# Pre-norm causal SiLU attention with gating, then top-2 mixture of experts

A Trainium2 kernel in Tile, and a series of changes to it. Each change is traced through the code, then its result is given.

For each of four batches and two 512-row blocks, `attend` yields units whose score matmuls go to the `sc` tile in PSUM; VectorE and ScalarE turn them into SiLU weights in `w`, and the next unit's turn emits `weigh`, which accumulates into the single `av` bank. After every unit `slot()` spends a budget of `SLOT` on pieces from three generator lanes: `closing` runs `finish`, `before` runs `prepare`, and `after` runs `fold` and `experts`. A piece marked `LATER` must be its lane's first in a call, and at most 0.5 of unused budget carries over. After the loads and the first setup, everything is emitted inside `tc.manual_schedule()`, so the generators' order is the order on each engine, while Tile supplies the semaphores and tile slots. `fold` multiplies each expert's two matrices into `wfold`, and `finish` leaves the attention residual in `x2`, which `experts` normalizes, routes and adds to its output.

## The reference

~~~python
import numpy as np
import jax
import jax.numpy as jnp
def _softmax(x, axis=-1):
    return jax.nn.softmax(x, axis=axis)
def _gelu(x):
    return jax.nn.gelu(x, approximate=True)
def _silu(x):
    return jax.nn.silu(x)
def _sigmoid(x):
    return jax.nn.sigmoid(x)
def _layernorm(x, axis=-1, eps=1e-05):
    m = jnp.mean(x, axis=axis, keepdims=True)
    v = jnp.var(x, axis=axis, keepdims=True)
    return (x - m) / jnp.sqrt(v + eps)
def _scatter_add(tgt, idx, src, axis=0):
    return tgt.at[idx].add(src)
def _segment_sum(src, seg, n):
    return jax.ops.segment_sum(src, seg, n)
kernel_name = 'mk_seq_preln_d1_jaxref_r8_1a4176'
def setup_inputs(seed: int=0):
    np.random.seed(seed)
    _w = jnp.asarray
    def _L0_attn_setup():
        import jax, jax.numpy as jnp
        import numpy as np
        NUM_HEADS = 8
        MAXLEN = 256
        NEG = -4294967295.0
        def silu(x):
            return x * jax.nn.sigmoid(x)
        key = jax.random.key(seed)
        ks = jax.random.split(key, 6)
        B, S, D = (4, 256, 128)
        std = 0.02
        return {'x': jax.random.normal(ks[0], (B, S, D), jnp.float32), 'Wq': jax.random.normal(ks[1], (D, D), jnp.float32) * std, 'Wk': jax.random.normal(ks[2], (D, D), jnp.float32) * std, 'Wv': jax.random.normal(ks[3], (D, D), jnp.float32) * std, 'Wu': jax.random.normal(ks[4], (D, D), jnp.float32) * std, 'rel_bias': jax.random.normal(ks[5], (2 * MAXLEN - 1, NUM_HEADS), jnp.float32) * std}
    _L0_attn_in = _L0_attn_setup()
    def _L0_ffn_setup():
        import jax, jax.numpy as jnp
        import numpy as np
        D_MODEL = 128
        HIDDEN = 512
        NUM_EXPERTS = 8
        TOP_K = 2
        key = jax.random.key(seed)
        k_x, k_g, k_in, k_out = jax.random.split(key, 4)
        bound_in = 1.0 / HIDDEN
        bound_out = 1.0 / D_MODEL
        x = jax.random.normal(k_x, (2, 256, D_MODEL), dtype=jnp.float32)
        w_gate = jax.random.uniform(k_g, (NUM_EXPERTS, D_MODEL), dtype=jnp.float32, minval=-D_MODEL ** (-0.5), maxval=D_MODEL ** (-0.5))
        w_in = jax.random.uniform(k_in, (NUM_EXPERTS, HIDDEN, D_MODEL), dtype=jnp.float32, minval=-bound_in, maxval=bound_in)
        w_out = jax.random.uniform(k_out, (NUM_EXPERTS, D_MODEL, HIDDEN), dtype=jnp.float32, minval=-bound_out, maxval=bound_out)
        return {'x': x, 'w_gate': w_gate, 'w_in': w_in, 'w_out': w_out}
    _L0_ffn_in = _L0_ffn_setup()
    _d = {'L0_attn_x': _L0_attn_in['x'], 'L0_attn_Wq': _L0_attn_in['Wq'], 'L0_attn_Wk': _L0_attn_in['Wk'], 'L0_attn_Wv': _L0_attn_in['Wv'], 'L0_attn_Wu': _L0_attn_in['Wu'], 'L0_attn_rel_bias': _L0_attn_in['rel_bias'], 'L0_ffn_w_gate': _L0_ffn_in['w_gate'], 'L0_ffn_w_in': _L0_ffn_in['w_in'], 'L0_ffn_w_out': _L0_ffn_in['w_out']}
    _x0 = _d['L0_attn_x']
    _d['L0_attn_x'] = jax.random.normal(jax.random.fold_in(jax.random.key(seed), 1), (4, 1024, 128), dtype=_x0.dtype)
    del _x0
    return _d
def reference(L0_attn_x, L0_attn_Wq, L0_attn_Wk, L0_attn_Wv, L0_attn_Wu, L0_attn_rel_bias, L0_ffn_w_gate, L0_ffn_w_in, L0_ffn_w_out):
    def _L0_attn_ref(x, Wq, Wk, Wv, Wu, rel_bias):
        import jax, jax.numpy as jnp
        import numpy as np
        NUM_HEADS = 8
        MAXLEN = 256
        NEG = -4294967295.0
        def silu(x):
            return x * jax.nn.sigmoid(x)
        B, S, D = x.shape
        H = NUM_HEADS
        hd = D // H
        Q = (x @ Wq).reshape(B, S, H, hd).transpose(0, 2, 1, 3)
        K = (x @ Wk).reshape(B, S, H, hd).transpose(0, 2, 1, 3)
        V = (x @ Wv).reshape(B, S, H, hd).transpose(0, 2, 1, 3)
        U = x @ Wu
        Q, K, V = (silu(Q), silu(K), silu(V))
        scores = jnp.einsum('bhsd,bhtd->bhst', Q, K)
        pos = jnp.arange(S)
        rel_idx = pos[:, None] - pos[None, :] + MAXLEN - 1
        bias = rel_bias[rel_idx]
        scores = scores + bias.transpose(2, 0, 1)[None]
        scores = scores / jnp.sqrt(jnp.asarray(hd, jnp.float32))
        causal = jnp.tril(jnp.ones((S, S), jnp.float32))
        scores = jnp.where(causal[None, None] == 0, NEG, scores)
        key_mask = jnp.sign(jnp.abs(K).sum(-1))
        scores = jnp.where(key_mask[:, :, None, :] == 0, NEG, scores)
        weights = silu(scores)
        attn = jnp.einsum('bhst,bhtd->bhsd', weights, V)
        attn = attn.transpose(0, 2, 1, 3).reshape(B, S, D)
        return attn * silu(U)
    def _L0_ffn_ref(x, w_gate, w_in, w_out):
        import jax, jax.numpy as jnp
        import numpy as np
        D_MODEL = 128
        HIDDEN = 512
        NUM_EXPERTS = 8
        TOP_K = 2
        B, S, D = x.shape
        E = w_in.shape[0]
        xt = x.reshape(-1, D)
        logits = (xt @ w_gate.T).astype(jnp.float32)
        top_logits, top_idx = jax.lax.top_k(logits, TOP_K)
        top_gates = jax.nn.softmax(top_logits, axis=-1).astype(x.dtype)
        gates = (jax.nn.one_hot(top_idx, E, dtype=x.dtype) * top_gates[..., None]).sum(axis=1)
        y = jnp.zeros_like(xt)
        for e in range(E):
            h = xt @ w_in[e].T
            y = y + gates[:, e:e + 1] * (h @ w_out[e].T)
        return y.reshape(B, S, D)
    x = L0_attn_x
    x = x + _L0_attn_ref(_layernorm(x, axis=-1), L0_attn_Wq, L0_attn_Wk, L0_attn_Wv, L0_attn_Wu, L0_attn_rel_bias)
    x = x + _L0_ffn_ref(_layernorm(x, axis=-1), L0_ffn_w_gate, L0_ffn_w_in, L0_ffn_w_out)
    return x
_drawn_inputs = setup_inputs
def setup_inputs(seed=0):
    import zlib
    import numpy as np
    out = dict(_drawn_inputs(seed))
    spreads = {}
    factors = {'L0_attn_Wq': 8.0,
     'L0_attn_Wk': 8.0,
     'L0_attn_Wv': 8.0,
     'L0_attn_Wu': 8.0,
     'L0_attn_rel_bias': 8.0,
     'L0_ffn_w_gate': 200.0,
     'L0_ffn_w_in': 200.0,
     'L0_ffn_w_out': 200.0}
    for name, (base, spread) in spreads.items():
        noise = np.random.default_rng([zlib.crc32(name.encode()), seed]).standard_normal(out[name].shape)
        drawn = base * np.exp(spread * noise) if base else spread * noise
        out[name] = jnp.asarray(drawn.astype(out[name].dtype))
    for name, factor in factors.items():
        out[name] = (out[name] * factor).astype(out[name].dtype)
    return out
~~~

## The kernel

This version passes the check below.

~~~python
from contextlib import ExitStack
import concourse.bass as bass
import concourse.tile as tile
from concourse import mybir
from concourse.masks import make_identity
from concourse._compat import with_exitstack
F32 = mybir.dt.float32
BF16 = mybir.dt.bfloat16
AF = mybir.ActivationFunctionType
ALU = mybir.AluOpType
AX = mybir.AxisListType
PSUM = bass.MemoryType.PSUM
DRAM = bass.MemoryType.DRAM
P = 128
H = 8
HD = 16
NQ = 4
MAXLEN = 256
NEAR = 384
TAB = 512
SB = 512
TPB = SB // P
E = 8
HID = 512
EPS = 1e-5
NEG = -4294967295.0
SCALE = 1.0 / HD**0.5
OFF = -3.0e38
EULER = 2.718281828459045
@with_exitstack
def preln_silu_attention_moe(
    ctx: ExitStack,
    tc: tile.TileContext,
    x: bass.AP,
    wq: bass.AP,
    wk: bass.AP,
    wv: bass.AP,
    wu: bass.AP,
    rel_biasT: bass.AP,
    w_gateT: bass.AP,
    w_in: bass.AP,
    w_outT: bass.AP,
    out: bass.AP,
):
    nc = tc.nc
    B, S, D = x.shape
    NR = rel_biasT.shape[1]
    NT = S // P
    NB = S // SB
    NC = HID // P
    cpool = ctx.enter_context(tc.tile_pool(name="cpool", bufs=1))
    xpool = ctx.enter_context(tc.tile_pool(name="xpool", bufs=B))
    bpool = ctx.enter_context(tc.tile_pool(name="bpool", bufs=2))
    wpool = ctx.enter_context(tc.tile_pool(name="wpool", bufs=3))
    spool = ctx.enter_context(tc.tile_pool(name="spool", bufs=2))
    wload = ctx.enter_context(tc.tile_pool(name="wload", bufs=2))
    dpool = ctx.enter_context(tc.tile_pool(name="dram", bufs=1, space=DRAM))
    ps_s = ctx.enter_context(tc.tile_pool(name="ps_s", bufs=1, space=PSUM))
    ps_a = ctx.enter_context(tc.tile_pool(name="ps_a", bufs=1, space=PSUM))
    ps_m = ctx.enter_context(tc.tile_pool(name="ps_m", bufs=3, space=PSUM))
    def misc():
        return ps_m.tile([P, SB], F32, tag="misc", name="misc")
    xs = [xpool.tile([P, NT, D], F32, tag="x", name=f"x{b}") for b in range(B)]
    def load_x(b, blk):
        t0 = blk * TPB
        nc.sync.dma_start(
            xs[b][:, t0 : t0 + TPB, :],
            x[b, blk * SB : (blk + 1) * SB, :].rearrange("(i p) d -> p i d", p=P),
        )
    NPAD = MAXLEN - 1 + TAB
    rb = cpool.tile([H, NPAD], F32, tag="rb", name="rb")
    nc.sync.dma_start(rb[:, NPAD - NR :], rel_biasT)
    load_x(0, 0)
    wcat = cpool.tile([P, 4, D], F32, tag="wcat", name="wcat")
    for i, w in ((1, wk), (0, wq), (2, wv), (3, wu)):
        nc.scalar.dma_start(wcat[:, i, :], w)
    nc.vector.tensor_copy(
        rb[:, : NPAD - NR], rb[:, NPAD - NR : NPAD - NR + 1].to_broadcast([H, NPAD - NR])
    )
    ext = dpool.tile([H, NPAD], F32, tag="ext", name="ext")
    nc.sync.dma_start(ext[:, :], rb)
    load_x(0, 1)
    near = cpool.tile([P, 2, NQ, TAB], F32, tag="near", name="near")
    for par in range(2):
        nc.sync.dma_start(
            near[:, par, :, :],
            bass.AP(
                ext.tensor, ext.offset + par * NPAD, [[1, P], [2 * NPAD, NQ], [1, TAB]]
            ),
        )
    cfar = cpool.tile([P, H], F32, tag="cfar", name="cfar")
    nc.scalar.dma_start(
        cfar, bass.AP(rel_biasT.tensor, rel_biasT.offset, [[0, P], [NR, H]])
    )
    def near_of(k0, par, d0, n):
        a = near[:, par, k0, TAB - 1 - d0 : TAB - d0]
        return bass.AP(a.tensor, a.offset, [list(a.ap[0]), [TAB, 2], [-1, n]])
    wgT = cpool.tile([P, E], F32, tag="wgT", name="wgT")
    nc.scalar.dma_start(wgT, w_gateT)
    experts_in = []
    for e0 in range(0, E, 2):
        if e0 in (0, 4):
            load_x(1, e0 // 4)
        both = []
        for tag, w in (("w_in", w_in), ("w_out", w_outT)):
            t = wload.tile([P, 2, NC, D], F32, tag=tag, name=f"{tag}_{e0}")
            nc.sync.dma_start(t, w[e0 : e0 + 2].rearrange("e (c p) d -> p e c d", p=P))
            both.append(t)
        experts_in.append(both)
    for n in range(2 * NB, B * NB):
        load_x(n // NB, n % NB)
    ident = cpool.tile([P, P], F32, tag="ident", name="ident")
    make_identity(nc, ident)
    mhalf = cpool.tile([P, TPB], F32, tag="mhalf", name="mhalf")
    nc.gpsimd.memset(mhalf, -0.5)
    wk2 = cpool.tile([P, 2, D], F32, tag="wk2", name="wk2")
    nc.vector.memset(wk2, 0.0)
    for par in range(2):
        nc.vector.tensor_copy(
            wk2[:, par, :].rearrange("p (k q c) -> p k q c", k=NQ, q=2)[:, :, par, :],
            wcat[:, 1, :].rearrange("p (k q c) -> p k q c", k=NQ, q=2)[:, :, par, :],
        )
    vps = [cpool.tile([P, NT, 2, NQ, 2, HD], F32, tag=f"vp{i}", name=f"vp{i}") for i in range(2)]
    euler = cpool.tile([P, NT], F32, tag="euler", name="euler")
    ones8 = cpool.tile([P, H], BF16, tag="ones8", name="ones8")
    rank = cpool.tile([P, NT, E], F32, tag="rank", name="rank")
    def constants():
        nc.vector.memset(vps[0], 0.0)
        nc.vector.tensor_scalar(cfar, cfar, SCALE, None, ALU.mult)
        nc.gpsimd.memset(ones8, 1.0)
        nc.gpsimd.affine_select(
            out=ones8, in_=ones8, compare_op=ALU.is_ge, fill=0.0,
            base=0, pattern=[[-HD, H]], channel_multiplier=1,
        )
        nc.gpsimd.affine_select(
            out=ones8, in_=ones8, compare_op=ALU.is_ge, fill=0.0,
            base=HD - 1, pattern=[[HD, H]], channel_multiplier=-1,
        )
        for par in range(2):
            diag = near[:, par, :, TAB - P :]
            nc.gpsimd.affine_select(
                out=diag, in_=diag, compare_op=ALU.is_ge, fill=NEG,
                base=P - 1, pattern=[[0, NQ], [-1, P]], channel_multiplier=-1,
            )
        nc.gpsimd.memset(euler, EULER)
        nc.gpsimd.iota(
            rank, pattern=[[0, NT], [-1, E]], base=E, channel_multiplier=0,
            allow_small_or_imprecise_dtypes=True,
        )
        nc.vector.memset(vps[1], 0.0)
    wfold = cpool.tile([P, E, D], F32, tag="wfold", name="wfold")
    LATER = True
    def fold():
        for e0, both in zip(range(0, E, 2), experts_in):
            for e in range(2):
                yield 0.9, not LATER
                pt = misc()
                for c in range(NC):
                    nc.tensor.matmul(
                        pt[:, :D], both[0][:, e, c, :], both[1][:, e, c, :],
                        start=(c == 0), stop=(c == NC - 1),
                    )
                nc.scalar.copy(wfold[:, e0 + e, :], pt[:, :D])
    def layernorm_T(src, dst, copy):
        yield 0.0, LATER
        st = spool.tile([P, TPB, 3], F32, tag="st", name="st")
        for i in range(0, TPB, 2):
            nc.vector.bn_stats(
                st[:, i : i + 2, :].rearrange("p i s -> p (i s)"),
                src[:, i : i + 2, :].rearrange("p i d -> p d i"),
            )
        rs = spool.tile([P, TPB], F32, tag="rs", name="rs")
        nc.vector.tensor_scalar(rs, st[:, :, 2], 1.0 / D, EPS, ALU.mult, ALU.add)
        nm = spool.tile([P, TPB], F32, tag="nm", name="nm")
        nc.vector.tensor_scalar(nm, st[:, :, 1], -1.0, None, ALU.mult)
        rstd = spool.tile([P, TPB], F32, tag="rstd", name="rstd")
        nc.gpsimd.tensor_tensor(rstd, rs, mhalf, ALU.pow)
        xn = spool.tile([P, TPB, D], F32, tag="xn", name="xn")
        for i in range(TPB):
            nc.gpsimd.tensor_scalar(
                xn[:, i, :], src[:, i, :], nm[:, i : i + 1], rstd[:, i : i + 1],
                ALU.add, ALU.mult,
            )
        yield 0.0, LATER
        yield 0.45, LATER
        pt = misc()
        for i in range(TPB):
            nc.tensor.transpose(pt[:, i * P : (i + 1) * P], xn[:, i, :], ident)
        copy(dst, pt)
    batches = {}
    def prepare(b, blk):
        if blk == 0:
            batches[b] = {
                "qT": bpool.tile([P, S], F32, tag="qT", name=f"qT{b}"),
                "kT": bpool.tile([P, 2, S], F32, tag="kT", name=f"kT{b}"),
                "vu": bpool.tile([P, NT, 2 * D], F32, tag="vu", name=f"vu{b}"),
                "x2": bpool.tile([P, NT, D], F32, tag="x2", name=f"x2{b}"),
                "vp": vps[b % 2],
            }
        qT, kT, vu, vp = (batches[b][n] for n in ("qT", "kT", "vu", "vp"))
        t0 = blk * TPB
        s0 = blk * SB
        xnT = spool.tile([P, SB], F32, tag="xnT", name="xnT")
        yield from layernorm_T(xs[b][:, t0 : t0 + TPB, :], xnT, nc.scalar.copy)
        for par in range(2):
            yield 0.86, par == 0
            pt = misc()
            nc.tensor.matmul(pt, wk2[:, par, :], xnT, start=True, stop=True)
            nc.scalar.activation(kT[:, par, s0 : s0 + SB], pt, AF.Silu)
        yield 0.86, not LATER
        pt = misc()
        nc.tensor.matmul(pt, wcat[:, 0, :], xnT, start=True, stop=True)
        nc.scalar.activation(qT[:, s0 : s0 + SB], pt, AF.Silu)
        nz = spool.tile([P, 2, SB], BF16, tag="nz", name="nz")
        nc.vector.tensor_scalar(nz, kT[:, :, s0 : s0 + SB], 0.0, None, ALU.not_equal)
        for i0 in range(0, TPB, 2):
            yield 0.9, i0 == 0
            pt = misc()
            for i in range(i0, i0 + 2):
                nc.tensor.matmul(
                    pt[:, (i - i0) * 2 * D : (i - i0 + 1) * 2 * D],
                    xnT[:, i * P : (i + 1) * P],
                    wcat[:, 2:, :].rearrange("p w d -> p (w d)"),
                    start=True, stop=True,
                )
            nc.scalar.activation(
                vu[:, t0 + i0 : t0 + i0 + 2, :].rearrange("p i d -> p (i d)"), pt, AF.Silu
            )
        yield 0.6, LATER
        pt = misc()
        for i in range(TPB):
            for par in range(2):
                nc.tensor.matmul(
                    pt[:, i * H : (i + 1) * H], nz[:, par, i * P : (i + 1) * P], ones8,
                    start=(par == 0), stop=(par == 1),
                )
        kmask = spool.tile([P, TPB, H], F32, tag="kmask", name="kmask")
        nc.vector.tensor_scalar(
            kmask.rearrange("p i h -> p (i h)"), pt[:, : TPB * H], 0.0, None, ALU.not_equal
        )
        for par in range(2):
            nc.gpsimd.tensor_tensor(
                vp[:, t0 : t0 + TPB, par, :, par, :],
                vu[:, t0 : t0 + TPB, :D].rearrange("p i (k q c) -> p i k q c", k=NQ, q=2)[
                    :, :, :, par, :
                ],
                kmask.rearrange("p i (k q) -> p i k q", q=2)[:, :, :, par]
                .unsqueeze(3)
                .to_broadcast([P, TPB, NQ, HD]),
                ALU.mult,
            )
    def attend(b, blk):
        qT, kT, vp = (batches[b][n] for n in ("qT", "kT", "vp"))
        q0 = blk * SB
        acc = ps_a.tile([P, SB], F32, tag="av", name="av")
        batches[b]["acc", blk] = acc
        jd = blk * TPB
        units = []
        for par in range(2):
            units += [[(par, j)] for j in range(jd + 1)]
            units.append([(par, jd + 1), (par, jd + 3)])
        units.append([(0, jd + 2), (1, jd + 2)])
        last = units[-1][-1]
        def scores(unit):
            ps = ps_s.tile([P, NQ, SB], F32, tag="sc", name="sc")
            w = wpool.tile([P, NQ, SB], F32, tag="w", name="w")
            parts = []
            c = 0
            for par, j in unit:
                lo = max(q0, j * P)
                n = q0 + SB - lo
                d0 = lo - j * P
                for k in range(NQ):
                    nc.tensor.matmul(
                        ps[:, k, c : c + n],
                        kT[k * 32 : (k + 1) * 32, par, j * P : (j + 1) * P],
                        qT[k * 32 : (k + 1) * 32, lo : lo + n],
                        start=True, stop=True,
                    )
                nn = n if d0 == 0 else max(0, min(n, NEAR - d0))
                parts.append((par, j, c, n, d0, nn))
                c += n
            for k0 in range(0, NQ, 2):
                c1 = 0
                for par, j, c, n, d0, nn in parts:
                    if nn:
                        nc.vector.tensor_tensor(
                            w[:, k0 : k0 + 2, c : c + nn],
                            ps[:, k0 : k0 + 2, c : c + nn],
                            near_of(k0, par, d0, nn),
                            ALU.add,
                        )
                        c1 = c + nn
                if c1:
                    nc.scalar.activation(
                        w[:, k0 : k0 + 2, :c1], w[:, k0 : k0 + 2, :c1], AF.Silu, scale=SCALE
                    )
                for par, j, c, n, d0, nn in parts:
                    if nn < n:
                        for k in range(k0, k0 + 2):
                            h = 2 * k + par
                            nc.scalar.activation(
                                w[:, k, c + nn : c + n], ps[:, k, c + nn : c + n], AF.Silu,
                                bias=cfar[:, h : h + 1], scale=SCALE,
                            )
            return parts, w
        def weigh(parts, w):
            for par, j, c, n, _, _ in parts:
                for k in range(NQ):
                    nc.tensor.matmul(
                        acc[k * 32 : (k + 1) * 32, SB - n :],
                        vp[:, j, par, k, :, :].rearrange("p q c -> p (q c)"),
                        w[:, k, c : c + n],
                        start=((par, j) == (0, 0)), stop=((par, j) == last),
                    )
        return units, scores, weigh
    def finish(b, blk, then=None):
        vu, x2, acc = (batches[b][n] for n in ("vu", "x2", ("acc", blk)))
        t0 = blk * TPB
        yield 0.0, not LATER
        av_sb = spool.tile([P, SB], F32, tag="av_sb", name="av_sb")
        nc.scalar.copy(av_sb, acc)
        yield 0.45, LATER
        pt = misc()
        for i in range(TPB):
            nc.tensor.transpose(pt[:, i * P : (i + 1) * P], av_sb[:, i * P : (i + 1) * P], ident)
        at = spool.tile([P, TPB, D], F32, tag="at", name="at")
        nc.vector.tensor_tensor(
            at, pt.rearrange("p (i d) -> p i d", d=D), vu[:, t0 : t0 + TPB, D:], ALU.mult
        )
        nc.gpsimd.tensor_tensor(
            x2[:, t0 : t0 + TPB, :], at, xs[b][:, t0 : t0 + TPB, :], ALU.add
        )
        if then:
            after.add(then)
    def experts(b, blks):
        x2 = batches[b]["x2"]
        n = len(blks) * TPB
        lg = spool.tile([P, NT, E], F32, tag="lg", name="lg")
        xT = []
        for k, blk in enumerate(blks):
            xT.append(spool.tile([P, SB], F32, tag=f"x2T{k}", name="x2T"))
            yield from layernorm_T(
                x2[:, blk * TPB : (blk + 1) * TPB, :], xT[k], nc.vector.tensor_copy
            )
            yield 0.9, LATER
            pt = misc()
            for i in range(TPB):
                nc.tensor.matmul(
                    pt[:, i * E : (i + 1) * E], xT[k][:, i * P : (i + 1) * P], wgT,
                    start=True, stop=True,
                )
            nc.vector.tensor_copy(
                lg[:, k * TPB : (k + 1) * TPB, :].rearrange("p i e -> p (i e)"),
                pt[:, : TPB * E],
            )
        def small(tag):
            return spool.tile([P, NT], F32, tag=tag, name=tag)[:, :n]
        def eight(tag):
            return spool.tile([P, NT, E], F32, tag=tag, name=tag)[:, :n, :]
        def wide(t):
            return t.unsqueeze(2).to_broadcast([P, n, E])
        lg = lg[:, :n, :]
        def first_of_largest(v, k):
            m = small(f"m{k}")
            nc.vector.tensor_reduce(m, v, AX.X, ALU.max)
            oh = eight(f"oh{k}")
            nc.vector.tensor_tensor(oh, v, wide(m), ALU.is_equal)
            nc.vector.tensor_tensor(oh, oh, rank[:, :n, :], ALU.mult)
            top = small(f"top{k}")
            nc.vector.tensor_reduce(top, oh, AX.X, ALU.max)
            nc.vector.tensor_tensor(oh, oh, wide(top), ALU.is_equal)
            return m, oh
        yield 0.0, LATER
        m1, oh1 = first_of_largest(lg, 1)
        yield 0.0, LATER
        rest = eight("rest")
        nc.vector.scalar_tensor_tensor(rest, oh1, OFF, lg, ALU.mult, ALU.add)
        m2, oh2 = first_of_largest(rest, 2)
        d = small("d")
        nc.vector.tensor_tensor(d, m2, m1, ALU.subtract)
        ex = small("ex")
        nc.gpsimd.tensor_tensor(ex, euler[:, :n], d, ALU.pow)
        yield 0.0, LATER
        yield 0.0, LATER
        den = small("den")
        nc.vector.tensor_scalar(den, ex, 1.0, None, ALU.add)
        g1 = small("g1")
        nc.vector.reciprocal(g1, den)
        g2 = small("g2")
        nc.vector.tensor_tensor(g2, ex, g1, ALU.mult)
        nc.vector.tensor_tensor(oh1, oh1, wide(g1), ALU.mult)
        nc.vector.tensor_tensor(oh2, oh2, wide(g2), ALU.mult)
        gates = eight("gates")
        nc.vector.tensor_tensor(gates, oh1, oh2, ALU.add)
        EH = SB // D
        for k, blk in enumerate(blks):
            y = spool.tile([P, TPB, D], F32, tag="y", name="y")
            for i in range(TPB):
                t = blk * TPB + i
                gy = spool.tile([P, E, D], F32, tag="gy", name="gy")
                for e0 in range(0, E, EH):
                    yield 0.86, not LATER
                    pt = misc()
                    nc.tensor.matmul(
                        pt, xT[k][:, i * P : (i + 1) * P],
                        wfold[:, e0 : e0 + EH, :].rearrange("p e d -> p (e d)"),
                        start=True, stop=True,
                    )
                    nc.vector.tensor_tensor(
                        gy[:, e0 : e0 + EH, :],
                        pt.rearrange("p (e d) -> p e d", d=D),
                        gates[:, k * TPB + i, e0 : e0 + EH].unsqueeze(2).to_broadcast([P, EH, D]),
                        ALU.mult,
                    )
                nc.gpsimd.tensor_tensor(gy[:, :4, :], gy[:, :4, :], gy[:, 4:, :], ALU.add)
                nc.gpsimd.tensor_tensor(gy[:, :2, :], gy[:, :2, :], gy[:, 2:4, :], ALU.add)
                nc.gpsimd.tensor_tensor(gy[:, 0, :], gy[:, 0, :], gy[:, 1, :], ALU.add)
                nc.gpsimd.tensor_tensor(y[:, i, :], gy[:, 0, :], x2[:, t, :], ALU.add)
            nc.sync.dma_start(
                out[b, blk * SB : (blk + 1) * SB, :].rearrange("(i p) d -> p i d", p=P), y
            )
    class Lane:
        def __init__(self):
            self.parts = []
            self.ahead = None
        def add(self, part):
            self.parts.append(part)
        def peek(self):
            while self.ahead is None and self.parts:
                self.ahead = next(self.parts[0], None)
                if self.ahead is None:
                    self.parts.pop(0)
            return self.ahead
        def run(self):
            self.ahead = next(self.parts[0], None)
            if self.ahead is None:
                self.parts.pop(0)
    lanes = closing, before, after = Lane(), Lane(), Lane()
    SLOT = 1.85
    left = 0.0
    def slot():
        nonlocal left
        left = min(left, 0.5) + SLOT
        stopped = set()
        ran = set()
        while len(stopped) < len(lanes):
            for lane in lanes:
                if lane in stopped:
                    continue
                ahead = lane.peek()
                if ahead is None or (ahead[1] and lane in ran) or ahead[0] > left:
                    stopped.add(lane)
                    continue
                left -= ahead[0]
                lane.run()
                ran.add(lane)
    with tc.manual_schedule():
        before.add(prepare(0, 0))
        while before.peek():
            before.run()
            if batches and "ready" not in batches:
                batches["ready"] = True
                constants()
        pending = None
        for b in range(B):
            for blk in range(NB):
                if (b, blk) == (0, 0):
                    before.add(prepare(0, 1))
                    after.add(fold())
                    before.add(prepare(1, 0))
                    before.add(prepare(1, 1))
                elif blk == 0 and b + 1 < B:
                    before.add(prepare(b + 1, 0))
                    before.add(prepare(b + 1, 1))
                units, scores, weigh = attend(b, blk)
                for unit in units:
                    now = scores(unit)
                    if pending:
                        pending[0](*pending[1:])
                        if pending[0] is not weigh:
                            pb, pblk = pending_of
                            then = None
                            if pblk == NB - 1:
                                then = experts(pb, list(range(NB)))
                            elif pb == B - 1:
                                then = experts(pb, [pblk])
                            closing.add(finish(pb, pblk, then))
                    pending = (weigh, *now)
                    slot()
                pending_of = b, blk
                if (b, blk) == (0, 0):
                    while before.peek() and len(before.parts) > 2:
                        before.run()
                elif blk == NB - 1:
                    while before.peek():
                        before.run()
        pending[0](*pending[1:])
        for lane in lanes:
            while lane.peek():
                lane.run()
        for part in finish(B - 1, NB - 1):
            pass
        for part in experts(B - 1, [NB - 1]):
            pass
_INS = [
    "L0_attn_x", "L0_attn_Wq", "L0_attn_Wk", "L0_attn_Wv", "L0_attn_Wu", "L0_attn_rel_bias",
    "L0_ffn_w_gate", "L0_ffn_w_in", "L0_ffn_w_out",
]
def kernel(**inputs):
    import numpy as np
    import concourse.bacc as bacc
    from concourse.bass_utils import run_bass_kernel_spmd
    nc = bacc.Bacc("TRN2", target_bir_lowering=False, num_devices=1)
    arrays, args = {}, []
    for name in _INS:
        a = np.asarray(inputs[name])
        if name == "L0_ffn_w_gate":
            a = a.T
        elif name == "L0_attn_rel_bias":
            a = a[::-1].T
        elif name == "L0_ffn_w_out":
            a = a.transpose(0, 2, 1)
        a = np.ascontiguousarray(a)
        arrays[f"in_{name}"] = a
        args.append(
            nc.dram_tensor(f"in_{name}", a.shape, mybir.dt.from_np(a.dtype), kind="ExternalInput").ap()
        )
    shape = inputs["L0_attn_x"].shape
    args.append(nc.dram_tensor("out_0", shape, F32, kind="ExternalOutput").ap())
    with tile.TileContext(nc) as tc:
        preln_silu_attention_moe(tc, *args)
    r = run_bass_kernel_spmd(nc, [arrays], core_ids=[0])
    return r.results[0]["out_0"]
~~~

## The check

Each version is built for the chip and then run in the instruction-level simulator with its race detector on. The run must end, and the outputs must be finite and agree with the reference within bounds. A version can fail by a data race (a PSUM bank conflict among them), a semaphore race, a deadlock, NaN or inf, wrong values, a read of memory that it has not written, or a refusal by the build. The simulator fills memory that was never written with NaN and refuses most reads of bytes that still belong to an earlier tile. Tile gives a tile its slot at its first write; tiles of one tag take their slots in the order in which the code first writes them, while other ready work may be reordered; a deadlock over slots is found when the kernel is built.

## Change 1, to the kernel above

~~~diff
--- before.py
+++ after.py
@@ -437,7 +437,7 @@
             if self.ahead is None:
                 self.parts.pop(0)
     lanes = closing, before, after = Lane(), Lane(), Lane()
-    SLOT = 1.85
+    SLOT = 1.6
     left = 0.0
     def slot():
         nonlocal left
~~~

The change lowers `SLOT`, the budget that `slot()` spends on lane pieces after each unit, from 1.85 to 1.6. Two things are to be checked: whether `experts(b)` emits its last read of `x2` before `finish(b + 2, 0)` first writes the `bpool` slot it shares, and whether `fold()` releases its `wload` tiles before `prepare(2, 0)`.

`x2` comes from `bpool` with `bufs=2`, so batch 2 needs batch 0's slot. `experts(0, [0, 1])` is queued in the second `slot()` call of `(1, 0)`, and `finish(2, 0)` writes its `x2` at the head of the second call of `(2, 1)`: 4 + 13 + 5 + 1 = 23 calls. Twelve `LATER` pieces go one per call, then come sixteen of 0.86, with `prepare` pieces served first. At 1.6 per call, five of the sixteen run by the end of `(1, 1)` and twelve before the write.

The reads of `x2[:, t, :]` for t = 6 and 7 are thus emitted on GPSIMD behind that write, and the Trainium skill's page "PSUM — Partial Sum Buffer" calls this queue strict FIFO. The write waits for a slot; batch 0's slot waits for those two reads, batch 1's for `experts(1, ...)`, not yet begun. Both stand behind the write, so the circle is closed.

`fold()` has eight pieces of 0.9, all emitted by the second call of `(0, 1)`. `wload` is released long before `prepare(2, 0)`, but the build still deadlocks on `x2`.

Verdict: it deadlocks.

Result: the version deadlocked.

~~~text
DeadlockException: Deadlock detected!
Tile x22_786 (needed by I-1568, InstTensorTensor from kernel.py::331) is waiting for a slot of tag 'x2' of pool 'bpool' (bufs=2); all of that tag's slots are held by x20_151, x21_404.
If the tiles on a line above must be live at the same time, raise bufs= for their tag or give some of them another tag.
  line 531, in kernel: with tile.TileContext(nc) as tc:
~~~

## Change 2, to the kernel above

~~~diff
--- before.py
+++ after.py
@@ -152,15 +152,19 @@
     LATER = True
     def fold():
         for e0, both in zip(range(0, E, 2), experts_in):
+            yield 0.9, not LATER
+            pt = misc()
             for e in range(2):
-                yield 0.9, not LATER
-                pt = misc()
                 for c in range(NC):
                     nc.tensor.matmul(
-                        pt[:, :D], both[0][:, e, c, :], both[1][:, e, c, :],
+                        pt[:, e * D : (e + 1) * D], both[0][:, e, c, :], both[1][:, e, c, :],
                         start=(c == 0), stop=(c == NC - 1),
                     )
-                nc.scalar.copy(wfold[:, e0 + e, :], pt[:, :D])
+                if e == 0:
+                    yield 0.9, LATER
+            nc.scalar.copy(
+                wfold[:, e0 : e0 + 2, :].rearrange("p e d -> p (e d)"), pt[:, : 2 * D]
+            )
     def layernorm_T(src, dst, copy):
         yield 0.0, LATER
         st = spool.tile([P, TPB, 3], F32, tag="st", name="st")
~~~

The change makes `fold()` gather two experts' products in one `misc` tile, with a `yield` between them and one copy into `wfold`. Two things are to be checked: whether the other lanes can still get `ps_m` slots while `fold()` holds `pt` across that `yield`, and whether the first expert's finished sums survive the second expert's `start` matmul in the same bank.

`ps_m` has `bufs=3`, and every `misc` user outside `fold()` writes its tile and emits its last read within one piece, with no `yield` between. Only `fold()` keeps a tile across a `yield`, and only one, since its copy is emitted before the next `misc()`. Two slots of the free pool remain. The hardest stretch follows the fifth unit of `(0, 0)`: `fold()` holds its fourth tile while the drain of `prepare(0, 1)` emits four more. Their readers are emitted beside them and none needs `fold()`, so the two slots keep turning over.

`pt` is `[P, SB]` in F32, 512 × 4 bytes: one bank. Expert 0 finishes all four `c` steps in columns 0 to 127 before expert 1 issues `start=(c == 0)` on columns 128 to 255. The Trainium skill's page "PSUM — Partial Sum Buffer" states that a group's first matmul clears the written bits of the whole bank on those quadrants, not its data. No later matmul touches expert 0's columns, so its sums stay until the copy reads `pt[:, : 2 * D]`, 256 columns for two rows of `wfold`.

Verdict: it passes the check.

Result: the version passed the check.

## Change 3, to the kernel above

~~~diff
--- before.py
+++ after.py
@@ -437,7 +437,7 @@
             if self.ahead is None:
                 self.parts.pop(0)
     lanes = closing, before, after = Lane(), Lane(), Lane()
-    SLOT = 1.85
+    SLOT = 1.75
     left = 0.0
     def slot():
         nonlocal left
~~~

The change lowers `SLOT`, the budget each `slot()` call adds for lane pieces, from 1.85 to 1.75. Two things are to be checked: whether `finish` still emits its copy of `acc` into `av_sb` before the next block's `weigh` first writes the single `av` slot, and whether `experts(b)` emits its last read of `x2` before `finish(b + 2, 0)` reuses that slot.

`ps_a` has `bufs=1`. In a block's first unit the old block's last `weigh` is emitted, `finish` joins `closing`, and `slot()` runs. The first piece of `finish` is `yield 0.0, not LATER`: it costs nothing, `closing` is the first lane, and the previous `finish` has long ended. The copy into `av_sb` is therefore emitted in that call at 1.75 as at 1.85, and the new `weigh` first writes `av` in the second unit.

`x2` has `bufs=2`. `experts(0, ...)` is queued in the second call of `(1, 0)`. At 1.75 per call with up to 0.5 carried, its twelfth `LATER` piece runs in the eighth call of `(1, 1)`. Nine of its sixteen 0.86 pieces are emitted by that block's end and the other seven in the five calls of `(2, 0)`, while `finish(2, 0)` writes in the second call of `(2, 1)`.

`experts(1, ...)` starts in the first call of `(2, 1)`, reaches its 0.86 pieces in the twelfth, and ends in the first call of `(3, 1)`, one call before `finish(3, 0)` writes. Each reused slot's reads precede its new write.

Verdict: it passes the check.

Result: the version passed the check.
